# A change to a kernel

A Trainium2 kernel in raw Bass. Each change is traced through the code before it is run; then its result is given, and at the end why.

## The inputs

The reference program's inputs, by name, type and shape:

~~~text
L0_attn_x: float32 [8, 512, 512]
L0_attn_W: float32 [512, 512]
L0_attn_target_W: float32 [512, 512]
L0_attn_delta_W: float32 [512, 512]
L0_ffn_W_syn: float32 [2048, 512]
L0_ffn_b_syn: float32 [2048]
L0_ffn_W_out: float32 [512, 2048]
L0_ffn_b_out: float32 [512]
L0_ffn_gamma: float32 [512]
L0_ffn_beta: float32 [512]
~~~

## The kernel

This version passes the check below.

~~~python
import concourse.bass as bass
from concourse import mybir
from contextlib import ExitStack
FP32 = mybir.dt.float32
FP16 = mybir.dt.float16
I32 = mybir.dt.int32
ALU = mybir.AluOpType
ACT = mybir.ActivationFunctionType
AX = mybir.AxisListType.X
P = 128
TOK, D, N = 4096, 512, 2048
TILES = TOK // P
PAIRS = TILES // 2
KD = D // P
KN = N // P
QB = 4
HALF = N // 2
NZ = 256
BANK = 512
TOPK = max(1, int(N * (1.0 - 0.9)))
LN_EPS = 1e-5
H_LIMIT = 16384.0
X_SCALE = 512.0
U_SCALE = X_SCALE * X_SCALE
VAR_EPS = LN_EPS * X_SCALE * X_SCALE
SS_SCALE = 1.0 / D ** 3
ROUNDS = 5
SPREAD = 1.2945
MIDDLE = TOPK - 4.5
SIGN_MID = 2 * MIDDLE - N
SLOPE = 0.9 / (2 * N * 0.1755)
DAMP = 0.4
GATE = 8.5
LOWEST = -3.0e38
EARLY, BETWEEN = 30, 8
LATE = {31: 8, 32: 18}
L_SEL, L_MM3, L_LN2, L_OUT = 2, 3, 4, 4
A_X, A_LN1, A_MM1 = 1, 3, 3
LAST = TILES - 1 + L_OUT
ZS, XS, OS = 6, 8, 3
TAIL = 4
def live(t):
    return 0 <= t < TILES
def upto(t):
    return min(max(t + 1, 0), TILES)
def postln_kernel(nc, x, xT, wT, dwT, w_synT, b_syn, w_outT, b_out, gamma, beta, out):
    ctx = ExitStack()
    with ctx:
        def sb(name, shape, dt=FP32):
            return ctx.enter_context(nc.sbuf_tensor(name, shape, dt))
        def pb(name, shape, dt=FP32):
            return ctx.enter_context(nc.psum_tensor(name, shape, dt))
        def sem(name):
            return ctx.enter_context(nc.semaphore(name))
        def wait(eng, s, value):
            if value > 0:
                eng.wait_ge(s, value)
        t_syn = sb("t_syn", [P, KD, N], FP16)
        t_out = sb("t_out", [P, KN, D], FP16)
        weff = sb("weff", [P, KD, D])
        bias_z = sb("bias_z", [P, N])
        vecs = sb("vecs", [P, 3, D])
        bout_s, gamma_s, beta_s = vecs[:, 0, :], vecs[:, 1, :], vecs[:, 2, :]
        ones = sb("ones", [P, P])
        place = sb("place", [P, 8])
        cst = sb("cst", [P, 4])
        xT_sb = sb("xT_sb", [P, 2, KD, 2 * P])
        x1s = sb("x1s", [P, XS, D])
        x1b = sb("x1b", [P, 2, D])
        x1g = sb("x1g", [P, 2, D])
        xh = sb("xh", [P, 2, 2, D], FP16)
        xhT = sb("xhT", [P, 2, 2 * KD, P], FP16)
        z_sb = sb("z_sb", [P, ZS, N])
        w_sb = sb("w_sb", [P, N])
        hh = sb("hh", [P, 2, 2, N], FP16)
        hT = sb("hT", [P, 2, 2, KN, P], FP16)
        junk = sb("junk", [P, 2, N], FP16)
        junk_ln = sb("junk_ln", [P, 3, D], FP16)
        y_sb = sb("y_sb", [P, 2, D])
        sums = sb("sums", [P, 2, 2])
        nmean = sb("nmean", [P, 2, 2])
        ss = sb("ss", [P, 2, 3])
        var = sb("var", [P, 2, 3])
        rs = sb("rs", [P, 2, 3])
        b3 = sb("b3", [P, 2])
        t_col = sb("t_col", [P, 2, ROUNDS])
        base = sb("base", [P, 2])
        slope = sb("slope", [P, 2, ROUNDS])
        dev = sb("dev", [P, 2, ROUNDS])
        signs = sb("signs", [P, 2, ROUNDS])
        tmp = sb("tmp", [P, 4])
        start = sb("start", [P, 5])
        m8 = sb("m8", [P, 2, 8])
        pick = sb("pick", [P, 2, 8])
        thr = sb("thr", [P, 2])
        hit = sb("hit", [P, 2])
        ok = sb("ok", [P, 2])
        flag = sb("flag", [1, 1], I32)
        psyn = sb("psyn", [P, KD + 1])
        nsyn = sb("nsyn", [P, 1])
        pout = sb("pout", [P, KD])
        wsum = sb("wsum", [P, KD])
        wmean = sb("wmean", [P, KD])
        part = sb("part", [P, 3])
        part_out = sb("part_out", [P, 1])
        sc = sb("sc", [P, 20])
        b_in = sb("b_in", [P, KN])
        b_sq = sb("b_sq", [P, KN])
        z_ps = pb("z_ps", [P, 2, HALF])
        u_ps = pb("u_ps", [P, BANK])
        o_ps = [pb(f"o_ps{k}", [P, BANK]) for k in range(OS)]
        neg_syn = hT[:, 0, 0, :, :].rearrange("p k t -> p (k t)")
        neg_out = hT[:, 1, 1, :, :].rearrange("p k t -> p (k t)")
        side = [hT[:, j, 1 - j, 8 * k:8 * (k + 1), :].rearrange("p k t -> p (k t)") for j in range(2) for k in range(2)]
        syn_in = [z_sb[:, k, :] for k in range(KD)]
        out_in = [hh[:, k, :, :].rearrange("p h n -> p (h n)").bitcast(FP32) for k in range(2)] + \
                 [z_sb[:, KD + k, :] for k in range(2)]
        dw_in = w_sb[:, :].rearrange("p (k n) -> p k n", k=KD)
        ident = y_sb[:, 0, 0:P]
        x_loaded = [sem(f"x_loaded{j}") for j in range(2)]
        weff_loaded = [sem(f"weff_loaded{h}") for h in range(2)]
        syn_loaded = [sem(f"syn_loaded{k}") for k in range(KD)]
        out_loaded = [sem(f"out_loaded{k}") for k in range(KD)]
        vec_loaded = sem("vec_loaded")
        bsyn_loaded = sem("bsyn_loaded")
        b_loaded = sem("b_loaded")
        stored = [sem(f"stored{j}") for j in range(2)]
        pool_setup = sem("pool_setup")
        consts_made = sem("consts_made")
        weff_made = sem("weff_made")
        vecs_made = sem("vecs_made")
        abs_summed = sem("abs_summed")
        nnz_summed = sem("nnz_summed")
        part_summed = sem("part_summed")
        sums_ready = sem("sums_ready")
        scaled = sem("scaled")
        over = sem("over")
        t_syn_made = sem("t_syn_made")
        t_out_made = sem("t_out_made")
        setup_step = sem("setup_step")
        b_norm2 = sem("b_norm2")
        b_norm = sem("b_norm")
        sigma_var = sem("sigma_var")
        sigma_step = sem("sigma_step")
        u_ready = sem("u_ready")
        sq_done = [sem(f"sq_done{k}") for k in range(3)]
        r_mean = sem("r_mean")
        v_mean = sem("v_mean")
        ln_var = sem("ln_var")
        rs_ready = sem("rs_ready")
        b3_ready = sem("b3_ready")
        x1_ready = sem("x1_ready")
        x_hi = sem("x_hi")
        x_lo = sem("x_lo")
        xT_done = [sem(f"xT_done{j}") for j in range(2)]
        z_ready = sem("z_ready")
        z_evac = sem("z_evac")
        counted = sem("counted")
        t_first = sem("t_first")
        base_made = sem("base_made")
        t_second = sem("t_second")
        update_step = sem("update_step")
        updated = [sem(f"updated{r}") for r in (2, 3)]
        masked = sem("masked")
        max8_done = sem("max8_done")
        thr_made = sem("thr_made")
        selected = sem("selected")
        flag_ready = sem("flag_ready")
        flag_read = sem("flag_read")
        h_made = sem("h_made")
        h_checked = sem("h_checked")
        h_hi = sem("h_hi")
        h_lo = sem("h_lo")
        hiT = [[sem(f"hiT{j}{i}") for i in range(j + 1)] for j in range(2)]
        loT = [[sem(f"loT{j}{i}") for i in range(j + 1)] for j in range(2)]
        x1b_made = sem("x1b_made")
        x1g_made = sem("x1g_made")
        m3_done = sem("m3_done")
        r_made = sem("r_made")
        centred = sem("centred")
        v_made = sem("v_made")
        y_ready = sem("y_ready")
        def ln_no(s):
            return s + A_LN1 + 1
        def count_no(t, r):
            s = t + (r == ROUNDS - 1)
            whole = 4 * upto(s - 1) + upto(s - 2)
            order = [0] * live(s) + [4] * live(s - 1) + [1, 2, 3] * live(s)
            if s == 1:
                order = [0, 1, 4, 2, 3]
            return whole + order.index(r) + 1
        def parts(t):
            return [slice(0, HALF), slice(HALF, N)] if t == TILES - 1 else [slice(0, N)]
        def chunks(cut):
            return slice(cut.start // P, cut.stop // P)
        def flag_at(t):
            if t < OS:
                return o_ps[t][0:1, 0:1]
            return z_ps[0:1, 1, 0:1]
        block = ctx.enter_context(nc.Block())
        @block.sync
        def _(sp):
            xT_v = xT.rearrange("(k p) t -> p k t", p=P)
            out_v = out.rearrange("(t p) d -> p t d", p=P)
            syn_v = w_synT.rearrange("(k p) n -> p k n", p=P)
            outw_v = w_outT.rearrange("(k p) d -> p k d", p=P)
            def load(pair):
                j = pair % 2
                wait(sp, u_ready, 2 * pair - 2)
                sp.dma_start(xT_sb[:, j, :, :], xT_v[:, :, pair * 2 * P:(pair + 1) * 2 * P]).then_inc(x_loaded[j], 16)
            def load_out(k):
                dst = out_in[k].rearrange("p (c d) -> p c d", d=D)
                sp.dma_start(dst, outw_v[:, QB * k:QB * (k + 1), :]).then_inc(out_loaded[k], 16)
            wT_v, dwT_v = (a.rearrange("(k p) n -> p k n", p=P) for a in (wT, dwT))
            for h in range(2):
                sp.dma_start(weff[:, 2 * h:2 * h + 2, :], wT_v[:, 2 * h:2 * h + 2, :]).then_inc(weff_loaded[h], 16)
                sp.dma_start(dw_in[:, 2 * h:2 * h + 2, :], dwT_v[:, 2 * h:2 * h + 2, :]).then_inc(weff_loaded[h], 16)
            load(0)
            sp.dma_start(b_in[:, :], b_syn.rearrange("(p a) -> p a", p=P)).then_inc(b_loaded, 16)
            for k in range(KD):
                sp.dma_start(syn_in[k], syn_v[:, k, :]).then_inc(syn_loaded[k], 16)
            def transpose_x(t):
                j = t % 2
                sp.wait_ge(x_hi, t + 1)
                sp.wait_ge(x_lo, t + 1)
                wait(sp, z_ready, 2 * t - 2)
                sp.dma_start_transpose(out=xhT[:, j, :, :], in_=xh[:, j, :, :].rearrange("p h d -> p (h d)"))\
                    .then_inc(xT_done[j], 16)
            def transpose_hi(t):
                j = t % 2
                sp.wait_ge(h_checked, t + 1)
                for i, cut in enumerate(parts(t)):
                    sp.wait_ge(h_hi, t + 1 + i)
                    wait(sp, m3_done, t - 1)
                    sp.dma_start_transpose(out=hT[:, j, 0, chunks(cut), :], in_=hh[:, j, 0, cut]).then_inc(hiT[j][i], 16)
            def transpose_lo(t):
                j = t % 2
                for i, cut in enumerate(parts(t)):
                    sp.wait_ge(h_lo, t + 1 + i)
                    wait(sp, m3_done, t - 1)
                    sp.dma_start_transpose(out=hT[:, j, 1, chunks(cut), :], in_=hh[:, j, 1, cut]).then_inc(loT[j][i], 16)
            def store(t):
                j = t % 2
                sp.wait_ge(y_ready, t + 1)
                sp.dma_start(out_v[:, t:t + 1, :], y_sb[:, j:j + 1, :]).then_inc(stored[j], 16)
            transpose_x(0)
            sp.dma_start(bias_z[:, :], b_syn.rearrange("(a n) -> a n", a=1).broadcast_to([P, N]))\
                .then_inc(bsyn_loaded, 16)
            load(1)
            load_out(0)
            load_out(1)
            load_out(2)
            transpose_x(1)
            load_out(3)
            for k, src in enumerate((b_out, gamma, beta)):
                sp.dma_start(vecs[:, k, :], src.rearrange("(a n) -> a n", a=1).broadcast_to([P, D])).then_inc(vec_loaded, 16)
            load(2)
            for s in range(1, LAST + 2):
                if s % 2 and (s + 5) // 2 < PAIRS:
                    load((s + 5) // 2)
                if live(s + A_X):
                    transpose_x(s + A_X)
                if live(s - L_SEL):
                    transpose_hi(s - L_SEL)
                    transpose_lo(s - L_SEL)
                if live(s - 1 - L_OUT):
                    store(s - 1 - L_OUT)
            for j in range(2):
                sp.wait_ge(stored[j], 16 * (TILES // 2))
        @block.gpsimd
        def _(pool):
            g = nc.gpsimd
            made = 0
            for ap, value in ((ident, 0.0), (ones[:, :], 1.0), (cst[:, 0:3], -0.5), (cst[:, 3:4], 0.5),
                              (sums[:, :, :], 0.0), (ss[:, :, :], 0.0), (nmean[:, :, :], 0.0)):
                g.memset(ap, value).then_inc(pool_setup, 1)
                made += 1
            for k in range(8):
                g.memset(place[:, k:k + 1], float(N - 2 * (TOPK - 1 - k))).then_inc(pool_setup, 1)
                made += 1
            pool.wait_ge(pool_setup, made)
            g.affine_select(out=ident, in_=ident, compare_op=ALU.not_equal, fill=1.0, base=0,
                            pattern=[[-1, P]], channel_multiplier=1).then_inc(consts_made, 1)
            pool.wait_ge(consts_made, 1)
            def bias_norm():
                pool.wait_ge(b_norm2, 1)
                g.tensor_tensor(sc[:, 3:4], sc[:, 16:17], cst[:, 3:4], ALU.pow).then_inc(b_norm, 1)
            def sigma():
                pool.wait_ge(sigma_var, 1)
                g.tensor_tensor(start[:, 0:1], sc[:, 14:15], cst[:, 3:4], ALU.pow).then_inc(sigma_step, 1)
                pool.wait_ge(sigma_step, 1)
                g.tensor_scalar(start[:, 1:2], start[:, 0:1], SPREAD, sc[:, 17:18], ALU.mult, ALU.add).then_inc(sigma_step, 1)
                g.tensor_scalar(start[:, 2:3], start[:, 0:1], -SLOPE, None, ALU.mult).then_inc(sigma_step, 1)
                pool.wait_ge(sigma_step, 3)
                g.tensor_scalar(start[:, 3:4], start[:, 2:3], SIGN_MID, start[:, 1:2], ALU.mult, ALU.add).then_inc(sigma_step, 1)
                g.tensor_scalar(start[:, 4:5], start[:, 2:3], SIGN_MID, None, ALU.mult).then_inc(sigma_step, 1)
                pool.wait_ge(sigma_step, 5)
            def mean_r(t):
                pool.wait_ge(r_made, t + 1)
                wait(pool, centred, t - 1)
                g.tensor_scalar(nmean[:, 0, t % 2:t % 2 + 1], sums[:, 0, t % 2:t % 2 + 1], -1.0 / D, None, ALU.mult)\
                    .then_inc(r_mean, 1)
            def mean_v(t):
                pool.wait_ge(v_made, t + 1)
                wait(pool, b3_ready, t - 1)
                g.tensor_scalar(nmean[:, 1, t % 2:t % 2 + 1], sums[:, 1, t % 2:t % 2 + 1], -1.0 / D, None, ALU.mult)\
                    .then_inc(v_mean, 1)
            def scales(s):
                j, a, l, e = s % 2, s + A_LN1, s - L_MM3, s - L_OUT
                wait(pool, sq_done[0], upto(a))
                wait(pool, sq_done[1], upto(l))
                wait(pool, sq_done[2], upto(e))
                g.tensor_scalar(var[:, j, :], ss[:, j, :], SS_SCALE, VAR_EPS, ALU.mult, ALU.add).then_inc(ln_var, 1)
                pool.wait_ge(ln_var, ln_no(s))
                g.tensor_tensor(rs[:, j, :], var[:, j, :], cst[:, 0:3], ALU.pow).then_inc(rs_ready, 1)
                if live(e):
                    pool.wait_ge(rs_ready, ln_no(s))
                    pool.wait_ge(v_mean, e + 1)
                    g.tensor_tensor(b3[:, j:j + 1], nmean[:, 1, e % 2:e % 2 + 1], rs[:, j, 2:3], ALU.mult).then_inc(b3_ready, 1)
            def add_bout(t):
                pool.wait_ge(x1_ready, t + 1)
                wait(pool, r_made, t - 1)
                g.tensor_tensor(x1b[:, t % 2, :], x1s[:, t % XS, :], bout_s, ALU.add).then_inc(x1b_made, 1)
            def add_beta(t):
                wait(pool, v_made, t - 1)
                g.tensor_tensor(x1g[:, t % 2, :], x1s[:, t % XS, :], beta_s, ALU.add).then_inc(x1g_made, 1)
            steps_made = [0]
            def step(ins):
                steps_made[0] += 1
                ins.then_inc(update_step, 1)
                return steps_made[0]
            def second_base(t):
                pool.wait_ge(t_first, t + 1)
                g.tensor_tensor(base[:, t % 2:t % 2 + 1], t_col[:, t % 2, 1:2], start[:, 4:5], ALU.add).then_inc(base_made, 1)
            def update(t, r):
                j = t % 2
                signed, new, old = signs[:, j, r:r + 1], dev[:, j, r:r + 1], dev[:, j, r - 1:r]
                before = slope[:, j, r - 1:r] if r > 2 else start[:, 2:3]
                q = [tmp[:, k:k + 1] for k in range(4)]
                if r == 2:
                    pool.wait_ge(counted, count_no(t, 1))
                    made_old = step(g.tensor_scalar(old, signs[:, j, r - 1:r], SIGN_MID, None, ALU.add))
                    pool.wait_ge(update_step, made_old)
                pool.wait_ge(counted, count_no(t, r))
                crossed = step(g.tensor_scalar(q[0], signed, SIGN_MID, old, ALU.add, ALU.mult))
                made_dev = step(g.tensor_scalar(new, signed, SIGN_MID, None, ALU.add))
                pool.wait_ge(update_step, crossed)
                damp = step(g.tensor_scalar(q[1], q[0], 0.0, -DAMP, ALU.is_lt, ALU.mult))
                move = new
                if r == ROUNDS - 2:
                    pool.wait_ge(update_step, made_dev)
                    squared = step(g.tensor_scalar(q[2], new, new, None, ALU.mult))
                pool.wait_ge(update_step, damp)
                damped = step(g.tensor_scalar(slope[:, j, r:r + 1], q[1], before, before, ALU.mult, ALU.add))
                if r == ROUNDS - 2:
                    pool.wait_ge(update_step, squared)
                    move = q[3]
                    far = step(g.tensor_scalar(move, q[2], GATE ** 2, new, ALU.is_gt, ALU.mult))
                    pool.wait_ge(update_step, far)
                    wait(pool, selected, t - 1)
                else:
                    pool.wait_ge(t_second, t + 1)
                    pool.wait_ge(update_step, damped)
                g.tensor_scalar(t_col[:, j, r + 1:r + 2], move, slope[:, j, r:r + 1], t_col[:, j, r:r + 1],
                                ALU.mult, ALU.add).then_inc(updated[r - 2], 1)
                pool.wait_ge(updated[r - 2], t + 1)
            scales(-3)
            scales(-2)
            bias_norm()
            sigma()
            scales(-1)
            for s in range(LAST + 1):
                l, e = s - L_MM3, s - L_OUT
                if live(s):
                    second_base(s)
                if live(l):
                    mean_r(l)
                if live(l + 1):
                    if l + 1 == 0:
                        pool.wait_ge(vecs_made, 1)
                    add_bout(l + 1)
                if live(s + A_LN1) or live(l) or live(e):
                    scales(s)
                if live(s):
                    update(s, 2)
                    update(s, 3)
                if live(l):
                    mean_v(l)
                if live(l + 1):
                    add_beta(l + 1)
        @block.scalar
        def _(act):
            a_ = nc.scalar
            def sum_syn(k, i, n):
                act.wait_ge(syn_loaded[k], 16)
                wait(act, abs_summed, i - 1)
                a_.activation(junk[:, i % 2, 0:n], syn_in[k][:, 0:n], ACT.Abs, accum_out=psyn[:, k:k + 1]).then_inc(abs_summed, 1)
            def sign_syn(i):
                c, k = divmod(i, KD)
                act.wait_ge(scaled, 1)
                wait(act, t_syn_made, i - 3)
                a_.activation(side[i % 4], syn_in[k][:, c * HALF:(c + 1) * HALF], ACT.Sign, bias=sc[:, 2:3])\
                    .then_inc(over, 1)
            def sum_out(k):
                act.wait_ge(out_loaded[k], 16)
                act.wait_ge(nnz_summed, 1)
                act.wait_ge(abs_summed, 2 + k)
                a_.activation(junk[:, k % 2, :], out_in[k], ACT.Abs, accum_out=pout[:, k:k + 1]).then_inc(abs_summed, 1)
            def sum_nnz():
                act.wait_ge(t_syn_made, KD)
                act.wait_ge(abs_summed, 2)
                a_.activation(junk[:, 0, 0:KD * NZ].rearrange("p (k n) -> p k n", k=KD), t_syn[:, :, 0:NZ], ACT.Square,
                              accum_out=nsyn[:, :]).then_inc(nnz_summed, 1)
            def square1(s, t):
                act.wait_ge(u_ready, t + 1)
                wait(act, ln_var, ln_no(s - 2))
                wait(act, sq_done[0], t)
                a_.activation(junk_ln[:, 0, :], u_ps[:, :], ACT.Square, scale=D / X_SCALE,
                              accum_out=ss[:, s % 2, 0:1]).then_inc(sq_done[0], 1)
            def square2(s, t):
                act.wait_ge(r_made, t + 1)
                wait(act, ln_var, ln_no(s - 2))
                wait(act, sq_done[1], t)
                a_.activation(junk_ln[:, 1, :], o_ps[t % OS][:, :], ACT.Square, bias=sums[:, 0, t % 2:t % 2 + 1], scale=-float(D),
                              accum_out=ss[:, s % 2, 1:2]).then_inc(sq_done[1], 1)
            def square3(s, t):
                act.wait_ge(v_made, t + 1)
                wait(act, ln_var, ln_no(s - 2))
                wait(act, sq_done[2], t)
                a_.activation(junk_ln[:, 2, :], o_ps[t % OS][:, :], ACT.Square, bias=sums[:, 1, t % 2:t % 2 + 1], scale=-float(D),
                              accum_out=ss[:, s % 2, 2:3]).then_inc(sq_done[2], 1)
            def count(t, r):
                j = t % 2
                if r == 0:
                    act.wait_ge(z_evac, 2 * t + 2)
                    act.wait_ge(sigma_step, 5)
                    act.wait_ge(nnz_summed, 1)
                    act.wait_ge(abs_summed, 4)
                    at = start[:, 1:2]
                else:
                    at = t_col[:, j, r:r + 1]
                    if r == 1:
                        act.wait_ge(t_first, t + 1)
                    elif r == 2:
                        act.wait_ge(t_second, t + 1)
                    else:
                        act.wait_ge(updated[r - 3], t + 1)
                    if r == ROUNDS - 1:
                        wait(act, selected, t - 1)
                n = count_no(t, r)
                wait(act, counted, n - 2)
                a_.activation(junk[:, n % 2, :], z_sb[:, t % ZS, :], ACT.Sign, bias=at, scale=-1.0,
                              accum_out=signs[:, j, r:r + 1]).then_inc(counted, 1)
            def first_step(t):
                act.wait_ge(counted, count_no(t, 0))
                a_.activation(t_col[:, t % 2, 1:2], signs[:, t % 2, 0:1], ACT.Identity,
                              bias=start[:, 3:4], scale=start[:, 2:3]).then_inc(t_first, 1)
            def second_step(t):
                act.wait_ge(counted, count_no(t, 1))
                act.wait_ge(base_made, t + 1)
                a_.activation(t_col[:, t % 2, 2:3], signs[:, t % 2, 1:2], ACT.Identity,
                              bias=base[:, t % 2:t % 2 + 1], scale=start[:, 2:3]).then_inc(t_second, 1)
            def ln1_out(s, t):
                act.wait_ge(rs_ready, ln_no(s))
                wait(act, x1g_made, t - XS + 1)
                a_.activation(x1s[:, t % XS, :], u_ps[:, :], ACT.Copy, scale=rs[:, s % 2, 0:1]).then_inc(x1_ready, 1)
            def hi_x(t):
                act.wait_ge(x1_ready, t + 1)
                wait(act, xT_done[t % 2], 16 * (t // 2))
                a_.activation(xh[:, t % 2, 0, :], x1s[:, t % XS, :], ACT.Copy).then_inc(x_hi, 1)
            def ln3_out(s, t):
                act.wait_ge(b3_ready, t + 1)
                wait(act, stored[t % 2], 16 * (t // 2))
                a_.activation(y_sb[:, t % 2, :], o_ps[t % OS][:, :], ACT.Identity, bias=b3[:, s % 2:s % 2 + 1],
                              scale=rs[:, s % 2, 2:3]).then_inc(y_ready, 1)
            def hi_h(t):
                wait(act, h_lo, t - 1)
                wait(act, hiT[t % 2][0], 16 * (t // 2))
                for i, cut in enumerate(parts(t)):
                    act.wait_ge(h_made, t + 1 + i)
                    a_.activation(hh[:, t % 2, 0, cut], w_sb[:, cut], ACT.Copy, scale=sc[:, 6:7]).then_inc(h_hi, 1)
            square1(-3, 0)
            ln1_out(-3, 0)
            hi_x(0)
            sum_syn(2, 0, N)
            sum_syn(3, 1, HALF)
            square1(-2, 1)
            sign_syn(0)
            sign_syn(1)
            sign_syn(2)
            ln1_out(-2, 1)
            hi_x(1)
            sign_syn(3)
            sign_syn(4)
            sum_nnz()
            for i in range(5, 8):
                sign_syn(i)
            sum_out(0)
            square1(-1, 2)
            sum_out(1)
            count(0, 0)
            first_step(0)
            ln1_out(-1, 2)
            hi_x(2)
            count(0, 1)
            second_step(0)
            square1(0, 3)
            count(0, 2)
            ln1_out(0, 3)
            count(0, 3)
            hi_x(3)
            for s in range(1, LAST + 1):
                l, e, a = s - L_MM3, s - L_OUT, s + A_LN1
                if live(s):
                    count(s, 0)
                if s == TILES:
                    count(s - 1, 4)
                if live(l):
                    square2(s, l)
                if live(a):
                    square1(s, a)
                if live(s):
                    first_step(s)
                if live(s - 1) and 1 < s < TILES:
                    count(s - 1, 4)
                if live(s):
                    count(s, 1)
                    second_step(s)
                if s == 1:
                    count(0, 4)
                if live(s):
                    count(s, 2)
                if live(a):
                    ln1_out(s, a)
                if s == TILES:
                    ln3_out(s, e)
                if live(s - 1):
                    hi_h(s - 1)
                if live(s):
                    count(s, 3)
                if live(a):
                    hi_x(a)
                if live(l):
                    square3(s + 1, l)
                if live(e) and s != TILES:
                    ln3_out(s, e)
        @block.vector
        def _(dve):
            v = nc.vector
            nstep = [0]
            def link(ins):
                nstep[0] += 1
                ins.then_inc(setup_step, 1)
                dve.wait_ge(setup_step, nstep[0])
            def syn_weights(i):
                c, k = divmod(i, KD)
                below_lo = neg_syn[:, (i % 2) * HALF:(i % 2 + 1) * HALF]
                wait(dve, t_syn_made, i - 1)
                link(v.tensor_scalar(below_lo, syn_in[k][:, c * HALF:(c + 1) * HALF], sc[:, 2:3], -1.0, ALU.is_lt, ALU.mult))
                dve.wait_ge(over, i + 1)
                v.tensor_tensor(t_syn[:, k, c * HALF:(c + 1) * HALF], side[i % 4], below_lo, ALU.max).then_inc(t_syn_made, 1)
            def first_weights(h):
                ks = range(2 * h, 2 * h + 2)
                dve.wait_ge(weff_loaded[h], 32)
                for k in ks:
                    v.scalar_tensor_tensor(weff[:, k, :], weff[:, k, :], 1.0, dw_in[:, k, :], ALU.mult, ALU.add,
                                           accum_out=wsum[:, k:k + 1]).then_inc(setup_step, 1)
                nstep[0] += 2
                dve.wait_ge(setup_step, nstep[0])
                dve.wait_ge(consts_made, 1)
                for k in ks:
                    at = weff[:, k, k * P:(k + 1) * P]
                    v.tensor_tensor(at, at, ident, ALU.add).then_inc(setup_step, 1)
                nstep[0] += 2
                link(v.tensor_scalar(wmean[:, 2 * h:2 * h + 2], wsum[:, 2 * h:2 * h + 2], 1.0, -U_SCALE / D, ALU.add, ALU.mult))
                for k in ks:
                    v.tensor_scalar(weff[:, k, :], weff[:, k, :], U_SCALE, wmean[:, k:k + 1], ALU.mult, ALU.add)\
                        .then_inc(weff_made, 1)
            def sum_syn(k, n0, i):
                dve.wait_ge(syn_loaded[k], 16)
                src = syn_in[k][:, n0:N]
                link(v.scalar_tensor_tensor(w_sb[:, n0:N], src, -1.0, src, ALU.mult, ALU.max, accum_out=psyn[:, i:i + 1]))
            def first_sums():
                dve.wait_ge(b_loaded, 16)
                v.tensor_reduce(part[:, 1:2], b_in[:, :], AX, ALU.add).then_inc(setup_step, 1)
                nstep[0] += 1
                link(v.tensor_tensor(b_sq[:, :], b_in[:, :], b_in[:, :], ALU.mult))
                link(v.tensor_reduce(part[:, 2:3], b_sq[:, :], AX, ALU.add))
            def syn_scale():
                dve.wait_ge(abs_summed, 2)
                v.tensor_reduce(part[:, 0:1], psyn[:, :], AX, ALU.add).then_inc(part_summed, 1)
                dve.wait_ge(sums_ready, 1)
                link(v.tensor_scalar(sc[:, 0:1], o_ps[0][:, 0:1], 1.0 / (N * D), None, ALU.mult))
                link(v.tensor_scalar(sc[:, 1:2], sc[:, 0:1], 1e-8, 0.5, ALU.add, ALU.mult))
                v.tensor_scalar(sc[:, 2:3], sc[:, 1:2], -1.0, None, ALU.mult).then_inc(scaled, 1)
                dve.wait_ge(scaled, 1)
                v.tensor_copy(sc[:, 16:17], o_ps[0][:, 2:3]).then_inc(b_norm2, 1)
                link(v.tensor_scalar(sc[:, 17:18], o_ps[0][:, 1:2], 1.0 / N, None, ALU.mult))
            def scaling():
                dve.wait_ge(b_norm, 1)
                link(v.scalar_tensor_tensor(sc[:, 4:5], sc[:, 0:1], float(D), sc[:, 3:4], ALU.mult, ALU.add))
                link(v.tensor_scalar(sc[:, 4:5], sc[:, 4:5], 1e-20, None, ALU.max))
                link(v.tensor_scalar(sc[:, 5:6].bitcast(I32), sc[:, 4:5].bitcast(I32), 0x7F800000, None,
                                     ALU.bitwise_and))
                link(v.reciprocal(sc[:, 6:7], sc[:, 5:6]))
                link(v.tensor_scalar(sc[:, 6:7], sc[:, 6:7], H_LIMIT, None, ALU.mult))
            def spread():
                v.tensor_scalar(sc[:, 7:8], sc[:, 0:1], 1.0 / X_SCALE, None, ALU.mult).then_inc(setup_step, 1)
                v.tensor_scalar(sc[:, 12:13], sc[:, 16:17], 1.0 / N, None, ALU.mult).then_inc(setup_step, 1)
                v.tensor_scalar(sc[:, 13:14], sc[:, 17:18], sc[:, 17:18], None, ALU.mult).then_inc(setup_step, 1)
                v.tensor_scalar(sc[:, 15:16], sc[:, 0:1], sc[:, 0:1], 1.0 / NZ, ALU.mult, ALU.mult).then_inc(setup_step, 1)
                nstep[0] += 4
                dve.wait_ge(setup_step, nstep[0])
                link(v.tensor_tensor(sc[:, 12:13], sc[:, 12:13], sc[:, 13:14], ALU.subtract))
                link(v.tensor_scalar(sc[:, 12:13], sc[:, 12:13], 0.0, None, ALU.max))
            def spread_out():
                dve.wait_ge(sums_ready, 2)
                v.scalar_tensor_tensor(sc[:, 14:15], o_ps[1][:, 0:1], sc[:, 15:16], sc[:, 12:13], ALU.mult, ALU.add)\
                    .then_inc(sigma_var, 1)
            def sum_out(k):
                dve.wait_ge(out_loaded[k], 16)
                link(v.scalar_tensor_tensor(w_sb[:, :], out_in[k], -1.0, out_in[k], ALU.mult, ALU.max,
                                            accum_out=pout[:, k:k + 1]))
            def out_part():
                dve.wait_ge(abs_summed, 4)
                v.tensor_reduce(part_out[:, :], pout[:, :], AX, ALU.add).then_inc(part_summed, 1)
            def out_scale():
                dve.wait_ge(sums_ready, 3)
                link(v.tensor_scalar(sc[:, 8:9], o_ps[2][:, 0:1], 1.0 / (N * D), None, ALU.mult))
                link(v.tensor_scalar(sc[:, 9:10], sc[:, 8:9], 1e-8, 0.5, ALU.add, ALU.mult))
                link(v.tensor_scalar(sc[:, 10:11], sc[:, 9:10], -1.0, None, ALU.mult))
                link(v.tensor_scalar(sc[:, 11:12], sc[:, 5:6], sc[:, 8:9], X_SCALE / H_LIMIT, ALU.mult, ALU.mult))
            def out_weights(k):
                wait(dve, t_out_made, k)
                link(v.tensor_scalar(neg_out, out_in[k], sc[:, 10:11], None, ALU.is_lt))
                v.scalar_tensor_tensor(t_out[:, QB * k:QB * (k + 1), :].rearrange("p c d -> p (c d)"), out_in[k],
                                       sc[:, 9:10], neg_out, ALU.is_gt, ALU.subtract).then_inc(t_out_made, 1)
            def scale_vecs():
                dve.wait_ge(vec_loaded, 48)
                v.tensor_scalar(vecs[:, :, :], vecs[:, :, :], X_SCALE, None, ALU.mult).then_inc(vecs_made, 1)
            def lo_h(t):
                j = t % 2
                wait(dve, loT[j][0], 16 * (t // 2))
                for i, cut in enumerate(parts(t)):
                    dve.wait_ge(h_hi, t + 1 + i)
                    v.scalar_tensor_tensor(hh[:, j, 1, cut], w_sb[:, cut], sc[:, 6:7], hh[:, j, 0, cut], ALU.mult,
                                           ALU.subtract).then_inc(h_lo, 1)
            def below(t):
                dve.wait_ge(updated[-1], t + 1)
                wait(dve, max8_done, t)
                wait(dve, h_lo, t)
                z = z_sb[:, t % ZS, :]
                v.scalar_tensor_tensor(w_sb[:, :], z, t_col[:, t % 2, ROUNDS - 1:ROUNDS], z, ALU.is_le, ALU.mult)\
                    .then_inc(masked, 1)
            def top8(t):
                dve.wait_ge(masked, t + 1)
                v.max(out=m8[:, t % 2, :], in_=w_sb[:, :]).then_inc(max8_done, 1)
            def select(t):
                j = t % 2
                said = signs[:, j, ROUNDS - 1:ROUNDS]
                dve.wait_ge(max8_done, t + 1)
                dve.wait_ge(counted, count_no(t, 4))
                v.tensor_scalar(pick[:, j, :], place[:, :], said, None, ALU.is_equal, ALU.add,
                                accum_out=hit[:, j:j + 1]).then_inc(thr_made, 1)
                dve.wait_ge(thr_made, 2 * t + 1)
                v.scalar_tensor_tensor(ok[:, j:j + 1], m8[:, j, 0:1], t_col[:, j, ROUNDS - 1:ROUNDS], hit[:, j:j + 1],
                                       ALU.is_lt, ALU.mult).then_inc(selected, 1)
                v.scalar_tensor_tensor(pick[:, j, :], place[:, :], said, m8[:, j, :],
                                       ALU.is_equal, ALU.mult, accum_out=thr[:, j:j + 1]).then_inc(thr_made, 1)
            def evac(t, c):
                dve.wait_ge(z_ready, 2 * t + c + 1)
                if t == 0:
                    dve.wait_ge(bsyn_loaded, 16)
                if c == 0:
                    wait(dve, h_made, t - ZS + 1)
                if t == KD:
                    dve.wait_ge(t_out_made, KD)
                v.scalar_tensor_tensor(z_sb[:, t % ZS, c * HALF:(c + 1) * HALF], z_ps[:, c, :], sc[:, 7:8],
                                       bias_z[:, c * HALF:(c + 1) * HALF], ALU.mult, ALU.add).then_inc(z_evac, 1)
            def lo_x(t):
                j = t % 2
                dve.wait_ge(x_hi, t + 1)
                wait(dve, xT_done[j], 16 * (t // 2))
                v.tensor_tensor(xh[:, j, 1, :], x1s[:, t % XS, :], xh[:, j, 0, :], ALU.subtract).then_inc(x_lo, 1)
            def hidden(t):
                dve.wait_ge(thr_made, 2 * t + 2)
                for i, cut in enumerate(parts(t)):
                    z = z_sb[:, t % ZS, cut]
                    v.scalar_tensor_tensor(w_sb[:, cut], z, thr[:, t % 2:t % 2 + 1], z, ALU.is_ge, ALU.mult).then_inc(h_made, 1)
                    if i == 0:
                        general(t)
            def general(t):
                j = t % 2
                z = z_sb[:, t % ZS, :]
                dve.wait_ge(flag_ready, t + 1)
                v.tensor_copy(flag[:, :], flag_at(t)).then_inc(flag_read, 1)
                dve.wait_ge(flag_read, t + 1)
                good = dve.value_load(flag[0:1, 0:1], min_val=0, max_val=P)
                with dve.If(good != P):
                    dve.wait_ge(h_hi, t + 1)
                    dve.drain()
                    v.tensor_copy(w_sb[:, :], z)
                    dve.drain()
                    full, last = divmod(TOPK - 1, 8)
                    with dve.Fori(0, full):
                        v.max(out=m8[:, j, :], in_=w_sb[:, :])
                        dve.drain()
                        v.match_replace(out=w_sb[:, :], in_to_replace=m8[:, j, :], in_values=w_sb[:, :],
                                        imm_value=LOWEST)
                        dve.drain()
                    v.max(out=m8[:, j, :], in_=w_sb[:, :])
                    dve.drain()
                    v.tensor_scalar(thr[:, j:j + 1], m8[:, j, last:last + 1], 0.0, None, ALU.max)
                    dve.drain()
                    v.scalar_tensor_tensor(w_sb[:, :], z, thr[:, j:j + 1], z, ALU.is_ge, ALU.mult)
                    dve.drain()
                    v.tensor_scalar(hh[:, j, 0, :], w_sb[:, :], sc[:, 6:7], None, ALU.mult)
                    dve.drain()
                dve.sem_inc(h_checked, 1)
            def centre(t):
                dve.wait_ge(r_mean, t + 1)
                dve.wait_ge(sq_done[1], t + 1)
                if t == 0:
                    dve.wait_ge(vecs_made, 1)
                v.scalar_tensor_tensor(o_ps[t % OS][:, :], o_ps[t % OS][:, :], nmean[:, 0, t % 2:t % 2 + 1], gamma_s,
                                       ALU.add, ALU.mult).then_inc(centred, 1)
            def add_v(s, t):
                dve.wait_ge(centred, t + 1)
                dve.wait_ge(rs_ready, ln_no(s - 1))
                dve.wait_ge(x1g_made, t + 1)
                wait(dve, v_mean, t - 1)
                wait(dve, sq_done[2], t - 1)
                v.scalar_tensor_tensor(o_ps[t % OS][:, :], o_ps[t % OS][:, :], rs[:, (s - 1) % 2, 1:2], x1g[:, t % 2, :],
                                       ALU.mult, ALU.add, accum_out=sums[:, 1, t % 2:t % 2 + 1]).then_inc(v_made, 1)
            def add_r(t):
                dve.wait_ge(m3_done, t + 1)
                dve.wait_ge(x1b_made, t + 1)
                wait(dve, r_mean, t - 1)
                wait(dve, sq_done[1], t - 1)
                v.scalar_tensor_tensor(o_ps[t % OS][:, :], o_ps[t % OS][:, :], sc[:, 11:12], x1b[:, t % 2, :],
                                       ALU.mult, ALU.add, accum_out=sums[:, 0, t % 2:t % 2 + 1]).then_inc(r_made, 1)
            first_weights(0)
            first_weights(1)
            first_sums()
            sum_syn(0, 0, 0)
            lo_x(0)
            sum_syn(1, 0, 1)
            sum_syn(3, HALF, KD)
            syn_scale()
            for i in range(3):
                syn_weights(i)
            spread()
            syn_weights(3)
            lo_x(1)
            for i in range(4, 7):
                syn_weights(i)
            spread_out()
            evac(0, 0)
            syn_weights(7)
            evac(0, 1)
            scaling()
            sum_out(2)
            evac(1, 0)
            sum_out(3)
            out_part()
            lo_x(2)
            evac(1, 1)
            out_scale()
            out_weights(0)
            below(0)
            top8(0)
            out_weights(1)
            select(0)
            lo_x(3)
            evac(2, 0)
            hidden(0)
            scale_vecs()
            evac(2, 1)
            out_weights(2)
            lo_h(0)
            out_weights(3)
            for s in range(3, LAST + 1):
                f, l, d, a = s - L_SEL, s - L_MM3, s - L_LN2, s + A_X
                if s == 3:
                    evac(s, 0)
                if live(f):
                    below(f)
                    top8(f)
                if live(a):
                    lo_x(a)
                if live(f):
                    select(f)
                if live(d) and f != TILES - 1:
                    centre(d)
                if live(f):
                    hidden(f)
                if f == TILES - 1:
                    centre(d)
                if live(d):
                    add_v(s, d)
                if live(s) and s > 3:
                    evac(s, 0)
                if live(f):
                    lo_h(f)
                if live(s):
                    evac(s, 1)
                if live(l):
                    add_r(l)
        @block.tensor
        def _(pe):
            mm = nc.tensor.matmul
            def mm1(t):
                j = (t // 2) % 2
                pe.wait_ge(x_loaded[j], 16 * (t // 4 + 1))
                wait(pe, x1_ready, t)
                for k in range(KD):
                    if t == 0:
                        pe.wait_ge(weff_made, k + 1)
                    last = mm(u_ps[:, :], xT_sb[:, j, k, (t % 2) * P:(t % 2 + 1) * P], weff[:, k, :],
                              start=k == 0, stop=k == KD - 1)
                last.then_inc(u_ready, 1)
            def mm2(t, c):
                j = t % 2
                if c == 0:
                    pe.wait_ge(xT_done[j], 16 * (t // 2 + 1))
                if c == 1 and OS <= t - L_SEL:
                    pe.wait_ge(flag_read, t - L_SEL + 1)
                wait(pe, z_evac, 2 * t + c - 1)
                for k in range(KD):
                    if t == 0:
                        pe.wait_ge(t_syn_made, c * KD + k + 1)
                    for h in range(2):
                        for b in range(HALF // BANK):
                            n0 = c * HALF + b * BANK
                            last = mm(z_ps[:, c, b * BANK:(b + 1) * BANK], xhT[:, j, h * KD + k, :],
                                      t_syn[:, k, n0:n0 + BANK], start=k == 0 and h == 0,
                                      stop=k == KD - 1 and h == 1)
                last.then_inc(z_ready, 1)
            def mm3_hi(t):
                j = t % 2
                wait(pe, y_ready, t - OS + 1)
                if t < OS:
                    pe.wait_ge(flag_read, t + 1)
                for i, cut in enumerate(parts(t)):
                    pe.wait_ge(hiT[j][i], 16 if i else 16 * (t // 2 + 1))
                    for c in range(cut.start // P, cut.stop // P):
                        mm(o_ps[t % OS][:, :], hT[:, j, 0, c, :], t_out[:, c, :], start=c == 0, stop=False)
            def mm3_lo(t):
                j = t % 2
                for i, cut in enumerate(parts(t)):
                    pe.wait_ge(loT[j][i], 16 if i else 16 * (t // 2 + 1))
                    for c in range(cut.start // P, cut.stop // P):
                        last = mm(o_ps[t % OS][:, :], hT[:, j, 1, c, :], t_out[:, c, :], start=False, stop=c == KN - 1)
                last.then_inc(m3_done, 1)
            def flags(t):
                pe.wait_ge(selected, t + 1)
                wait(pe, flag_read, t)
                if t >= OS:
                    pe.wait_ge(z_evac, 2 * upto(t + 1))
                mm(flag_at(t), ones[:, 0:1], ok[:, t % 2:t % 2 + 1], start=True, stop=True).then_inc(flag_ready, 1)
            def total(dst, src, made, count):
                pe.wait_ge(made, count)
                mm(dst, ones[:, :], src, start=True, stop=True).then_inc(sums_ready, 1)
            def keep_busy(n, bank=z_ps[:, 1, BANK:BANK + P]):
                for _ in range(n):
                    mm(bank, ones[:, :], ones[:, :], start=True, stop=True)
            pe.wait_ge(consts_made, 1)
            keep_busy(EARLY)
            mm1(0)
            keep_busy(BETWEEN)
            mm1(1)
            keep_busy(BETWEEN)
            total(o_ps[0][:, 0:3], part[:, :], part_summed, 1)
            keep_busy(BETWEEN)
            mm2(0, 0)
            total(o_ps[1][:, 0:1], nsyn[:, :], nnz_summed, 1)
            mm1(2)
            mm2(0, 1)
            mm2(1, 0)
            mm1(3)
            mm2(1, 1)
            total(o_ps[2][:, 0:1], part_out[:, :], part_summed, 2)
            mm1(4)
            for s in range(2, LAST + 1):
                f, l = s - L_SEL, s - L_MM3
                if live(s):
                    mm2(s, 0)
                if live(s) and not OS <= f:
                    mm2(s, 1)
                if live(l):
                    if l == 0:
                        pe.wait_ge(t_out_made, KD)
                    mm3_hi(l)
                if live(f):
                    flags(f)
                if live(l):
                    mm3_lo(l)
                if live(s) and OS <= f:
                    mm2(s, 1)
                if live(s + A_MM1):
                    mm1(s + A_MM1)
                if s in LATE:
                    pe.wait_ge(x1_ready, TILES)
                    keep_busy(LATE[s], u_ps[:, 0:P])
_INS = ["x", "xT", "wT", "dwT", "w_synT", "b_syn", "w_outT", "b_out", "gamma", "beta"]
def kernel(L0_attn_x, L0_attn_W, L0_attn_target_W, L0_attn_delta_W, L0_ffn_W_syn, L0_ffn_b_syn, L0_ffn_W_out,
           L0_ffn_b_out, L0_ffn_gamma, L0_ffn_beta):
    import numpy as np
    import concourse.bacc as bacc
    from concourse.bass_utils import run_bass_kernel_spmd
    x = np.asarray(L0_attn_x)
    shape = x.shape
    x = x.reshape(TOK, D)
    host = {"x": x, "xT": x.T, "wT": np.asarray(L0_attn_W).T, "dwT": np.asarray(L0_attn_delta_W).T,
            "w_synT": np.asarray(L0_ffn_W_syn).T, "b_syn": np.asarray(L0_ffn_b_syn),
            "w_outT": np.asarray(L0_ffn_W_out).T, "b_out": np.asarray(L0_ffn_b_out),
            "gamma": np.asarray(L0_ffn_gamma), "beta": np.asarray(L0_ffn_beta)}
    nc = bacc.Bacc("TRN2", target_bir_lowering=False, num_devices=1)
    arrays, args = {}, []
    for name in _INS:
        a = np.ascontiguousarray(host[name])
        arrays[f"in_{name}"] = a
        args.append(nc.dram_tensor(f"in_{name}", a.shape, mybir.dt.from_np(a.dtype), kind="ExternalInput").ap())
    args.append(nc.dram_tensor("out_y", (TOK, D), FP32, kind="ExternalOutput").ap())
    postln_kernel(nc, *args)
    r = run_bass_kernel_spmd(nc, [arrays], core_ids=[0])
    return r.results[0]["out_y"].reshape(shape)
~~~

## The check

Each version is built for the chip and then run in the instruction-level simulator with its race detector on. The run must end, and the outputs must be finite and agree with the reference within bounds. A version can fail by a data race, a semaphore race, a deadlock, NaN or inf, wrong values, a read of memory that it has not written, or a refusal by the build. The simulator fills memory that was never written with NaN and refuses most reads of bytes that still belong to an earlier tile.

## Change 1, to the kernel above

~~~diff
--- before.py
+++ after.py
@@ -32,6 +32,7 @@
 DAMP = 0.4
 GATE = 8.5
 LOWEST = -3.0e38
+LAST_CUT = 192
 EARLY, BETWEEN = 30, 8
 LATE = {31: 8, 32: 18}
 L_SEL, L_MM3, L_LN2, L_OUT = 2, 3, 4, 4
@@ -180,6 +181,7 @@
         centred = sem("centred")
         v_made = sem("v_made")
         y_ready = sem("y_ready")
+        y_rest = sem("y_rest")
         def ln_no(s):
             return s + A_LN1 + 1
         def count_no(t, r):
@@ -242,6 +244,8 @@
             def store(t):
                 j = t % 2
                 sp.wait_ge(y_ready, t + 1)
+                if t == TILES - 1:
+                    sp.wait_ge(y_rest, 1)
                 sp.dma_start(out_v[:, t:t + 1, :], y_sb[:, j:j + 1, :]).then_inc(stored[j], 16)
             transpose_x(0)
             sp.dma_start(bias_z[:, :], b_syn.rearrange("(a n) -> a n", a=1).broadcast_to([P, N]))\
@@ -469,9 +473,10 @@
                 wait(act, xT_done[t % 2], 16 * (t // 2))
                 a_.activation(xh[:, t % 2, 0, :], x1s[:, t % XS, :], ACT.Copy).then_inc(x_hi, 1)
             def ln3_out(s, t):
+                cut = slice(0, LAST_CUT if t == TILES - 1 else D)
                 act.wait_ge(b3_ready, t + 1)
                 wait(act, stored[t % 2], 16 * (t // 2))
-                a_.activation(y_sb[:, t % 2, :], o_ps[t % OS][:, :], ACT.Identity, bias=b3[:, s % 2:s % 2 + 1],
+                a_.activation(y_sb[:, t % 2, cut], o_ps[t % OS][:, cut], ACT.Identity, bias=b3[:, s % 2:s % 2 + 1],
                               scale=rs[:, s % 2, 2:3]).then_inc(y_ready, 1)
             def hi_h(t):
                 wait(act, h_lo, t - 1)
@@ -532,8 +537,6 @@
                     count(s, 2)
                 if live(a):
                     ln1_out(s, a)
-                if s == TILES:
-                    ln3_out(s, e)
                 if live(s - 1):
                     hi_h(s - 1)
                 if live(s):
@@ -542,7 +545,7 @@
                     hi_x(a)
                 if live(l):
                     square3(s + 1, l)
-                if live(e) and s != TILES:
+                if live(e):
                     ln3_out(s, e)
         @block.vector
         def _(dve):
@@ -732,6 +735,13 @@
                 wait(dve, sq_done[2], t - 1)
                 v.scalar_tensor_tensor(o_ps[t % OS][:, :], o_ps[t % OS][:, :], rs[:, (s - 1) % 2, 1:2], x1g[:, t % 2, :],
                                        ALU.mult, ALU.add, accum_out=sums[:, 1, t % 2:t % 2 + 1]).then_inc(v_made, 1)
+            def last_out(s, t):
+                cut = slice(LAST_CUT, D)
+                dve.wait_ge(rs_ready, ln_no(s))
+                dve.wait_ge(v_mean, t + 1)
+                dve.wait_ge(stored[t % 2], 16 * (t // 2))
+                v.tensor_scalar(y_sb[:, t % 2, cut], o_ps[t % OS][:, cut], nmean[:, 1, t % 2:t % 2 + 1],
+                                rs[:, s % 2, 2:3], ALU.add, ALU.mult).then_inc(y_rest, 1)
             def add_r(t):
                 dve.wait_ge(m3_done, t + 1)
                 dve.wait_ge(x1b_made, t + 1)
@@ -798,6 +808,8 @@
                     centre(d)
                 if live(d):
                     add_v(s, d)
+                if d == TILES - 1:
+                    last_out(s, d)
                 if live(s) and s > 3:
                     evac(s, 0)
                 if live(f):
~~~

### Trace

1. Hunks, in order.
   - `LAST_CUT = 192` and semaphore `y_rest` are added.
   - `store` for t = 31 also waits for `y_rest` at 1.
   - `ln3_out` narrows `y_sb` and `o_ps` to columns 0:192 for t = 31.
   - The early `ln3_out` at s == 32 is removed, and the late call now runs for every live e.
   - New VectorE `last_out` reads `o_ps[t % OS]` columns 192:512, `nmean[:, 1, ...]` and `rs[:, ..., 2:3]`. It writes `y_sb` columns 192:512 and increments `y_rest`.
   - `last_out` is called after `add_v` when `d == TILES - 1`.

2. When the new call runs. `LAST = 31 + 4 = 35` and `L_LN2 = L_OUT = 4`, so d = e = 31 only at s = 35. There j = t % 2 = 1, s % 2 = 1 and `o_ps[31 % 3]` is `o_ps[1]`. After it in that trip, `live(35)`, `live(f = 33)` and `live(l = 32)` are all false, so it is VectorE's last instruction. For d below 31 it never runs.

3. Is `rs_ready` at `ln_no(35) = 39` reachable? `scales` runs for -3, -2, -1 and 0 to 35, since s + 3, s - 3 or s - 4 is live throughout. That is 39 increments. `scales(35)` waits for `sq_done[2]` at 32, made by `square3(35, 31)` in ScalarE trip 34. That waits for `v_made` at 32 from `add_v(35, 31)`, issued just before `last_out`. `add_v(35, 31)` needs only `ln_no(34) = 38`. The chain has no cycle.

4. Is the same-engine read after `add_v` safe? The Trainium skill states that VectorE's drain does not make a read-after-write safe. Here the `rs_ready` 39 wait closes it: `v_made` 32, then `sq_done[2]` 32, then `ln_var` 39, then `rs_ready` 39. `add_v` has therefore completed before `last_out` reads `o_ps[1]`.

5. The two scalars. `nmean[:, 1, 1:2]` for t = 31 is written by `mean_v(31)` in pool trip 34, which raises `v_mean` to 32. `last_out` waits for `v_mean` at t + 1 = 32. No later `mean_v` or `scales` exists to overwrite that column or `rs[:, 1, 2:3]`. Both are fp32 `[P, 1]` SBUF operands, the one tensor input is PSUM, and the output is fp32 SBUF. These operands are legal for VectorE.

6. Arithmetic. ScalarE gives `o * rs + b3` with `b3 = nmean * rs`. VectorE gives `(o + nmean) * rs`. They agree up to rounding. Columns 0:192 and 192:512 cover all 512 once.

7. `y_sb[:, 1, :]` reuse. The earlier stores on `stored[1]` are for tiles 1, 3, ..., 29: fifteen stores, 240. Both `ln3_out` and `last_out` wait for 16 * (31 // 2) = 240. Store 31 cannot add to that before both finish: it waits for `y_ready` 32 and `y_rest` 1. One increment meets the `y_rest` wait, and all earlier stores are required for 240, so no mixed count satisfies it early. The final sync wait of 256 on each parity still holds.

8. The moved `ln3_out(32, 28)`. Formerly it preceded `hi_h(31)`; now it follows `square3(33, 29)`. Could this close a cycle?
   - `square3(33, 29)` waits for `v_made` 30 from VectorE trip 33, after `hidden(31)`.
   - `hidden(31)` needs `flag_ready` 32, from `flags(31)` in TensorE trip 33. Before it, `mm3_hi(30)` needs `y_ready` 28, given by `ln3_out(27)` in ScalarE trip 31.
   - On TensorE `y_ready` 29 is first needed by `mm3_hi(31)` in trip 34.
   - `store(28)` follows `transpose_hi(31)` and `transpose_lo(31)` on sync. `lo_h(31)` needs `h_hi` from `hi_h(31)`, which ScalarE issues before `square3(33, 29)`.
   - `add_v(33, 29)` needs `ln_no(32) = 36`, and `scales(32)` needs `sq_done[2]` 29 and `sq_done[1]` 30, both issued earlier.
   No wait leads back to `y_ready` 29, so this closes.

9. Could the later read at s = 32 meet a rewritten `rs[:, 0, :]` or `b3[:, 0:1]`? The next writer is `scales(34)`, which waits for `sq_done[1]` 32 from `square2(34, 31)`. ScalarE's strict FIFO places that after `ln3_out(32, 28)`. `o_ps[28 % 3 = 1]` is next written by `mm3_hi(31)`, behind `y_ready` 29. Neither operand is overwritten early.

10. Who else touches `o_ps[1]` during `last_out`? ScalarE's `ln3_out(35, 31)` starts at `b3_ready` 32 and reads columns 0:192; VectorE reads 192:512 after `rs_ready` 39. Nothing orders them, and both columns lie in the same 2 KiB bank on all quadrants. The Trainium skill says that on silicon simultaneous ScalarE and VectorE reads of one bank × quadrant raise `PSUM_COLLISION`, even at disjoint columns. This is a real hazard on the chip. As a byte-level race it is none: the accesses are two reads of disjoint columns, and the last write, `add_v`, is ordered before both. Their outputs are disjoint halves of `y_sb`. Whether the check's race detector reports a read against a read in one bank is not shown by any printed line.

11. Weighing. Semaphore counts, reuse, values, coverage and loop order all close. The riskiest access is the pair of unordered reads of `o_ps[1]`. The write that both depend on is closed by `dve.wait_ge(rs_ready, ln_no(s))` on VectorE and by `act.wait_ge(b3_ready, t + 1)` on ScalarE. If the detector counts read pairs by bank, the result would be a data race. The check is a simulator run, and its race rule most naturally needs a write, so a pass is somewhat more likely.

Verdict before the run: it passes the check (chance of passing: 60 in 100).

### Result

The version failed with a data race.

~~~text
PsumBankConflict: PSUM bank conflict (core 0): Activation READ(o_ps1) and the earlier DVE READ(o_ps1) both use PSUM bank 6, partitions 0-31, and nothing orders them: the earlier instruction is DVE instruction #521 and engine Activation is only synchronized with DVE instructions through #520.
Prior Instruction I-6449 : DVE TensorScalarPtr wait:S[stored1]>=240 out=[dt.float32@y_sb_set+704:[[1024, 128], [1, 320]]] in=[dt.float32@o_ps1_set+192:[[512, 128], [1, 320]], dt.float32@nmean_set+3:[[4, 128], [1, 1]], dt.float32@rs_set+5:[[6, 128], [1, 1]]] op0=AluOpType.add reverse0=False op1=AluOpType.mult reverse1=False apply_transpose=False is_tensor_scalar_addr=False is_scalar_tensor_tensor=False is_tensor_tensor_scan=False negate_second_output=False  update:S[y_rest]++1
Current Instruction I-3784 : ACT Activation wait:S[stored1]>=240 out=[dt.float32@y_sb_set+512:[[1024, 128], [1, 192]]] in=[dt.float32@o_ps1_set:[[512, 128], [1, 192]], dt.float32@b3_set+1:[[2, 128], [1, 1]], dt.float32@rs_set+5:[[6, 128], [1, 1]], 0] func=ActivationFunctionType.Identity  update:S[y_ready]++1
~~~

## Trying a fix

Step 10 found this: DVE #521 is `last_out`, unordered against ScalarE's `ln3_out`; both read `o_ps1` in bank 6. One must leave the bank. Spent `x1b[:, 1, :]` can carry tile 31's sum to every reader; a wait between them would defeat the split.

~~~diff
--- before.py
+++ after.py
@@ -196,4 +196,6 @@
         def chunks(cut):
             return slice(cut.start // P, cut.stop // P)
+        def v_at(t):
+            return x1b[:, t % 2, :] if t == TILES - 1 else o_ps[t % OS][:, :]
         def flag_at(t):
             if t < OS:
@@ -432,5 +434,5 @@
                 wait(act, ln_var, ln_no(s - 2))
                 wait(act, sq_done[2], t)
-                a_.activation(junk_ln[:, 2, :], o_ps[t % OS][:, :], ACT.Square, bias=sums[:, 1, t % 2:t % 2 + 1], scale=-float(D),
+                a_.activation(junk_ln[:, 2, :], v_at(t), ACT.Square, bias=sums[:, 1, t % 2:t % 2 + 1], scale=-float(D),
                               accum_out=ss[:, s % 2, 2:3]).then_inc(sq_done[2], 1)
             def count(t, r):
@@ -477,5 +479,5 @@
                 act.wait_ge(b3_ready, t + 1)
                 wait(act, stored[t % 2], 16 * (t // 2))
-                a_.activation(y_sb[:, t % 2, cut], o_ps[t % OS][:, cut], ACT.Identity, bias=b3[:, s % 2:s % 2 + 1],
+                a_.activation(y_sb[:, t % 2, cut], v_at(t)[:, cut], ACT.Identity, bias=b3[:, s % 2:s % 2 + 1],
                               scale=rs[:, s % 2, 2:3]).then_inc(y_ready, 1)
             def hi_h(t):
@@ -734,5 +736,5 @@
                 wait(dve, v_mean, t - 1)
                 wait(dve, sq_done[2], t - 1)
-                v.scalar_tensor_tensor(o_ps[t % OS][:, :], o_ps[t % OS][:, :], rs[:, (s - 1) % 2, 1:2], x1g[:, t % 2, :],
+                v.scalar_tensor_tensor(v_at(t), o_ps[t % OS][:, :], rs[:, (s - 1) % 2, 1:2], x1g[:, t % 2, :],
                                        ALU.mult, ALU.add, accum_out=sums[:, 1, t % 2:t % 2 + 1]).then_inc(v_made, 1)
             def last_out(s, t):
@@ -741,5 +743,5 @@
                 dve.wait_ge(v_mean, t + 1)
                 dve.wait_ge(stored[t % 2], 16 * (t // 2))
-                v.tensor_scalar(y_sb[:, t % 2, cut], o_ps[t % OS][:, cut], nmean[:, 1, t % 2:t % 2 + 1],
+                v.tensor_scalar(y_sb[:, t % 2, cut], v_at(t)[:, cut], nmean[:, 1, t % 2:t % 2 + 1],
                                 rs[:, s % 2, 2:3], ALU.add, ALU.mult).then_inc(y_rest, 1)
             def add_r(t):
~~~

For tile 31 `square3`, `ln3_out` and `last_out` now read SBUF, so no two engines meet in bank 6. The new risk is reuse of `x1b[:, 1, :]`: its last reader, `add_r(31)`, is finished before `centred` reaches 32, which `add_v` awaits, and no later `add_bout` exists. `v_made` and `rs_ready` still order the write before its readers. No memory or semaphore count is added, so a pass is likely. Chance of passing: 93 in 100.

The patched version passed the check.

The pass confirms that the patched version has no race that the check sees and keeps values within bounds; it was not run on a chip. The patch cures the fault: tile 31's later readers use `x1b`, so both parts of the split may still overlap. What it gives up is PSUM as the source of ScalarE's last reads. A `y_ready` wait at `TILES` in `last_out` would also mend it, but loses that overlap.

## Why change 1 failed

The deciding rule is in the Trainium skill's page on PSUM: two engines may not use one bank and quadrant at once, reads included. Before the change ScalarE alone read the finished tile: VectorE's work ended with `add_v`, and `b3_ready` came after that. A chip is exposed too: the page measured such overlapping reads as mostly returning wrong data. This kernel's overlap on a chip is not run.

The trace in hindsight. Step 10 found the exact pair, said "Nothing orders them" and cited the rule, then set it aside: "As a byte-level race it is none". Step 11 assumed that "its race rule most naturally needs a write". The check works by bank and counts reads against reads, so bytes and writes were the wrong test. Once step 10 had the two engines, the bank and no wait between them, the forecast should have been a failure by a data race.

Step 4's order of `add_v` before `last_out` holds: the patched version keeps `dve.wait_ge(rs_ready, ln_no(s))`, now guarding the read of `x1b`. Step 7's 240 is the wait printed on both instructions, and step 3's 39 recounts correctly. Step 8's argument about the moved `ln3_out(32, 28)` also fits: the patched version keeps that placement and passes.

To carry over. When a change lets two of TensorE, ScalarE and VectorE use one PSUM bank and quadrant, look for waits, direct or through other engines, that order the two accesses; disjoint columns and the absence of a write do not excuse their lack.
